# A change to a kernel

A Trainium2 kernel in raw Bass for eight cores. Each change is traced through the code before it is run; then its result is given, and at the end why.

## The inputs

The reference program's inputs, by name, type and shape, before any split over the cores:

~~~text
L0_attn_hidden_states: float32 [8, 4096, 1024]
L0_attn_q_w: float32 [1024, 1024]
L0_attn_k_w: float32 [256, 1024]
L0_attn_v_w: float32 [256, 1024]
L0_attn_o_w: float32 [1024, 1024]
L0_attn_dw_r: float32 [1024, 1, 7]
L0_attn_pw_r: float32 [1024, 1024]
L0_attn_dw_i: float32 [1024, 1, 7]
L0_attn_pw_i: float32 [1024, 1024]
L0_attn_gate_w: float32 [1024, 1024]
L0_attn_alpha_raw: float32 [1]
L0_ffn_w_fc: float32 [4096, 1024]
L0_ffn_b_fc: float32 [4096]
L0_ffn_w_proj: float32 [1024, 4096]
L0_ffn_b_proj: float32 [1024]
~~~

## The kernel

This version passes the check below. Parts that the changes do not touch are left out, as marked.

~~~python
import numpy as np
import ml_dtypes
import concourse.bass as bass
import concourse.mybir as mybir
from concourse.bass_utils import run_bass_kernel_spmd
from concourse.alu_op_type import AluOpType
from contextlib import ExitStack
F32 = mybir.dt.float32
BF16 = mybir.dt.bfloat16
I32 = mybir.dt.int32
I16 = mybir.dt.int16
AF = mybir.ActivationFunctionType
AX = mybir.AxisListType
N_TOK = 4096
D = 1024
C = 64
KS = 7
HID = 4096
NSUB = 32
NT = 16
TT = 256
NG = 4
LR = 29
LI = 28
NL = (LR, LI)
EXPMASK = 0x7F800000
RS_K = float(257 << 23)
RS_KH = float(257 << 7)
ABS_SC = 1.0 - 2.0 ** -9
TINY = 1e-37
# ... lines 31 to 65 left out
SEQ = list(range(16, 32)) + list(range(16))
NSEQ = 32
def build_program():
    nc = bass.Bass("TRN2", target_bir_lowering=False,
                   dynamic_dma_scratch_size=16384)
    def din(name, shape, dtype):
        return nc.dram_tensor(name, list(shape), dtype, kind="ExternalInput").ap()
# ... lines 73 to 92 left out
    out_h = nc.dram_tensor("out", [N_TOK, D], F32, kind="ExternalOutput").ap()
    hg_s = nc.dram_tensor("hg_s", [16, 116, 2048], BF16, kind="Internal").ap()
    lo_s = nc.dram_tensor("lo_s", [4, 128, D], BF16, kind="Internal").ap()
    wfc_s = nc.dram_tensor("wfc_s", [16, 128, 2048], BF16, kind="Internal").ap()
    wpj_s = nc.dram_tensor("wpj_s", [16, 128, 2048], BF16, kind="Internal").ap()
    es = ExitStack()
    def sem(name):
        return es.enter_context(nc.semaphore("s_" + name))
# ... lines 101 to 153 left out
    s_gbc = sem("s_gbc")
    t_pw = sem("t_pw")
    v_h = sem("v_h")
    t_y = sem("t_y")
    wst_ld = [sem("wst_ld%d" % k) for k in range(4)]
    wq_st = [sem("wq_st%d" % k) for k in range(3)]
    wf_ld = [sem("wf_ld%d" % k) for k in range(4)]
    wp_ld = sem("wp_ld")
    v_wfree = sem("v_wfree")
    v_wq = sem("v_wq")
    t_wtr = sem("t_wtr")
    s_wev = sem("s_wev")
    xa_ld = sem("xa_ld")
    v_xfree = sem("v_xfree")
    v_xq = sem("v_xq")
    t_xtr = sem("t_xtr")
    s_xev = sem("s_xev")
    t_fc = sem("t_fc")
    s_gelu = sem("s_gelu")
    s_ab = sem("s_ab")
    v_ab = sem("v_ab")
    s_xn = sem("s_xn")
    v_int = sem("v_int")
    v_hq = sem("v_hq")
    t_pjc = sem("t_pjc")
    v_y = sem("v_y")
    s_th = sem("s_th")
    v_u = sem("v_u")
    v_vf = sem("v_vf")
    x2_ld = [sem("x2_ld0"), sem("x2_ld1")]
    v_out = sem("v_out")
    out_st = [sem("out_st0"), sem("out_st1")]
    t_last = sem("t_last")
    b_ld = sem("b_ld")
    def sb(name, shape, dtype, stack):
        return stack.enter_context(nc.sbuf_tensor(name, list(shape), dtype))
    I128b = sb("I128b_sb", (128, 128), BF16, es)
    rstd_t = sb("rstd_t", (128, NSUB), F32, es)
    nmr_t = sb("nmr_t", (128, NSUB), F32, es)
    bfc_t = sb("bfc_t", (128, 32), F32, es)
    psA = es.enter_context(nc.psum_tensor("psA", [128, 2048], F32))
    psB = es.enter_context(nc.psum_tensor("psB", [128, 2048], F32))
    Wv = sb("Wv_sb", (128, 128), BF16, es)
    es_f = ExitStack()
    WfcT = sb("WfcT", (128, 16 * 2048), BF16, es_f)
    WpjT = sb("WpjT", (128, 16 * 2048), BF16, es_f)
    h_t = sb("h_t", (128, 32 * TT), F32, es_f)
    hq_t = sb("hq_t", (128, 32 * TT), BF16, es_f)
    ab_t = sb("ab_t", (128, 3 * 512), BF16, es_f)
    acc_t = sb("acc_t", (128, 512), BF16, es_f)
    Hm = sb("Hm", (128, D), BF16, es_f)
    xa_t = sb("xa_t", (128, 1024), F32, es_f)
    xqT_t = sb("xqT_t", (128, 8 * TT), BF16, es_f)
    x2_t = [sb("x2_t%d" % k, (128, 1024), F32, es_f) for k in range(2)]
    es_th = ExitStack()
    th_t = sb("th_t", (128, 1024), F32, es_th)
    es_th.close()
    xi_t = sb("xi_t", (128, 1024), BF16, es_f)
    rsb_t = sb("rsb_t", (128, 256), BF16, es_f)
    scb_t = sb("scb_t", (128, 256), BF16, es_f)
    am32 = sb("am32", (128, 32), F32, es_f)
    sc32 = sb("sc32", (128, 32), BF16, es_f)
    th_pad = sb("th_pad", (128, 208), F32, es_f)
    bpj_t = sb("bpj_t", (128, 1024), F32, es_f)
    es_f.close()
    esM = ExitStack()
    cp_r = []
    cp_i = []
    for k in range(2):
        cp_r.append(sb("cp_r%d" % k, (128, 8 * 16 * LR), BF16, esM))
        cp_i.append(sb("cp_i%d" % k, (128, 8 * 16 * LI), BF16, esM))
    dwdg = sb("dwdg", (128, 112 * 128), BF16, esM)
    Hbr = sb("Hbr", (128, 8 * 16 * LR), BF16, esM)
    Fp = sb("Fp_sb", (128, 128), BF16, esM)
    es_pw = ExitStack()
    pwr = sb("pwr_sb", (128, 8 * D), BF16, es_pw)
    pwi = sb("pwi_sb", (128, 8 * D), BF16, es_pw)
    es_pw.close()
    QT = sb("QT", (128, 8 * 512), BF16, esM)
    KT = sb("KT", (128, 2 * 512), BF16, esM)
    V1 = sb("V1", (128, 16 * 65), BF16, esM)
    Pex = sb("Pex", (128, 2 * 1536), BF16, esM)
    PT = sb("PT", (128, 1536), BF16, esM)
    Ob = sb("Ob", (128, 512), BF16, esM)
    Lo = sb("Lo", (128, 4 * D), BF16, esM)
    mx = sb("mx", (128, 16), F32, esM)
    nb = sb("nb", (128, 16), F32, esM)
    rc = sb("rc", (128, 8), F32, esM)
    at_pad = sb("at_pad", (128, 464), F32, esM)
    gow = sb("gow", (128, 8 * D), BF16, esM)
    Hbi = sb("Hbi", (128, 8 * 16 * LR), BF16, esM)
    Hg = sb("Hg", (128, 4 * D), BF16, esM)
    gbc = sb("gbc", (128, D), F32, esM)
    g32 = sb("g32", (128, D), F32, esM)
    Ghl = sb("Ghl", (128, D), BF16, esM)
    GmT = sb("GmT", (128, 8 * 64), BF16, esM)
    XlTb = sb("XlTb", (128, 8 * 512), BF16, esM)
    es_q = ExitStack()
    qwA = sb("qwA_sb", (128, 8 * D), BF16, es_q)
    es_q.close()
    xt = sb("xt", (128, 4096), F32, esM)
    xnb_t = sb("xnb_t", (128, 2048), BF16, esM)
    kvw = sb("kvw_sb", (128, 16 * 256), BF16, esM)
    wab = sb("wab", (128, 2048), BF16, esM)
    bns = sb("bns", (128, 24), F32, esM)
    mv = sb("mv", (128, 4), F32, esM)
    cst = sb("cst", (128, 4), F32, esM)
    wam = sb("wam", (128, 64), F32, esM)
    wrs = sb("wrs", (128, 64), I32, esM)
    wsc = sb("wsc", (128, 64), BF16, esM)
    wa16 = sb("wa16", (128, 64), BF16, esM)
    NegI = sb("NegI_sb", (128, 128), BF16, esM)
    maskb = sb("maskb", (128, 128), BF16, esM)
    Sel = sb("Sel_sb", (128, 16 * LR), BF16, esM)
    dw_t = sb("dw_t", (128, 112), F32, esM)
    alpha_t = sb("alpha_t", (128, 1), F32, esM)
    alpha_th = sb("alpha_th", (128, 1), F32, esM)
    alpha_sg = sb("alpha_sg", (128, 1), F32, esM)
    m_pad = sb("m_pad", (128, 261), F32, esM)
    wst = sb("wst", (128, 2 * 2048), F32, esM)
    wq = sb("wq", (128, 2 * 2048), BF16, esM)
    esM.close()
    def OT(col, w):
        return qwA.ap()[:, col:col + w]
    def qw_ap(k, col):
        return qwA.ap()[:, D * k + col:D * k + col + 128]
    XL2 = kvw
    def bankA(k, w=512):
        return psA.ap()[:, 512 * k:512 * k + w]
    def bankB(k, w=512):
        return psB.ap()[:, 512 * k:512 * k + w]
    def half(t, k):
        return t.ap()[:, 1024 * (k % 2):1024 * (k % 2) + 1024]
    def quarter(t, k):
        return t.ap()[:, 1024 * (k % 4):1024 * (k % 4) + 1024]
    def dft_slot(n):
        lo = 0 if n < 8 and n % 2 == 1 else 1024
        return psB.ap()[:, lo:lo + 1024]
    def y_slot(n):
        ps = psA if n >= NSUB - 4 else psB
        return ps.ap()[:, 1024 * (n % 2):1024 * (n % 2) + 1024]
    def dwdg_ap(comp, j, dblk):
        off = 128 * (dblk + 8 * (j + 7 * comp))
        return dwdg.ap()[:, off:off + 128]
    def wslot(n):
        return n % 2 if n < 18 else (n - 18) % 4
    def wstage(n):
        k = wslot(n)
        if k < 2:
            return wst.ap()[:, 2048 * k:2048 * k + 2048]
        return (Hg if k == 2 else XlTb).ap().bitcast(F32)
    def wloads(n):
        return sum(1 for m in range(n + 1) if wslot(m) == wslot(n))
    def qslot(n):
        return n % 2 if n < 16 else (n - 14) % 3
    def wqs(n):
        k = qslot(n)
        if k == 2:
            return xnb_t.ap()
        return wq.ap()[:, 2048 * k:2048 * k + 2048]
    def wstored(n):
        return sum(1 for m in range(n) if qslot(m) == qslot(n))
    def wait_all_stored(e, k):
        e.wait_ge(wq_st[k], 16 * sum(1 for m in range(NSEQ) if qslot(m) == k))
    def wabs(n):
        return g32.ap().bitcast(BF16) if n % 2 else wab.ap()
    def wsrc(u):
        if u >= 16:
            return wfcP_h[128 * (u - 16):128 * (u - 15), :]
        return wpjP_h[128 * u:128 * u + 128, :]
    def wdst(u):
        if u >= 16:
            return wfc_s[u - 16]
        return wpj_s[u]
    def blk3(ap):
        return ap.rearrange("p (nb k) -> p nb k", k=32)
    def bc32(ap):
        return ap.unsqueeze(2).broadcast_to([128, 32, 32])
    def tok3(ap, w):
        return ap.rearrange("p (t k) -> p t k", k=w)
    NCST = 8
    def sync_program(e):
        e.dma_start(out=quarter(xt, 0), in_=x_h[0:128, :]).then_inc(x_ld[0], 16)
        e.dma_start(out=Fp.ap(), in_=Fp_h).then_inc(fp_ld, 16)
        e.dma_start(out=quarter(xt, 1), in_=x_h[128:256, :]).then_inc(x_ld[1], 16)
        e.dma_start(out=quarter(xt, 2), in_=x_h[256:384, :]).then_inc(x_ld[2], 16)
        e.dma_start(out=quarter(xt, 3), in_=x_h[384:512, :]).then_inc(x_ld[3], 16)
        e.dma_start(out=I128b.ap(), in_=I128b_h).then_inc(cst_ld, 16)
        e.dma_start(out=bfc_t.ap(), in_=bfcP_h).then_inc(cst_ld, 16)
        e.dma_start(out=Wv.ap(), in_=Wv_h).then_inc(cst_ld, 16)
        e.dma_start(out=NegI.ap(), in_=NegI_h).then_inc(cst_ld, 16)
        e.dma_start(out=maskb.ap(), in_=mask_h).then_inc(cst_ld, 16)
        e.dma_start(out=Sel.ap()[0:65, :], in_=Sel_h).then_inc(cst_ld, 16)
        e.dma_start(out=dw_t.ap(), in_=dw_h).then_inc(cst_ld, 16)
        e.dma_start(out=alpha_t.ap(), in_=alpha_h).then_inc(cst_ld, 16)
        for n in range(4, 12):
            load_xt(e, n)
        load_wu(e, 0)
        e.wait_ge(gw_ld, 16)
        load_wu(e, 1)
        for g in range(4):
            m = 4 * g
            load_wu(e, m + 2)
            load_xt(e, 8 * g + 12)
            load_xt(e, 8 * g + 13)
            store_wu(e, m)
            load_xt(e, 8 * g + 14)
            load_xt(e, 8 * g + 15)
            load_wu(e, m + 3)
            store_wu(e, m + 1)
            load_xt(e, 8 * g + 16)
            load_xt(e, 8 * g + 17)
            load_wu(e, m + 4)
            store_wu(e, m + 2)
            load_xt(e, 8 * g + 18)
            load_xt(e, 8 * g + 19)
            load_wu(e, m + 5)
            store_wu(e, m + 3)
        load_wu(e, 18)
        store_wu(e, 16)
        load_wu(e, 19)
        store_wu(e, 17)
        load_wu(e, 20)
        store_wu(e, 18)
        load_wu(e, 21)
        e.wait_ge(t_conv, 64)
        e.wait_ge(t_pw, 32)
        for b in range(4):
            for n in (19 + 2 * b, 20 + 2 * b):
                load_wu(e, n + 3)
                store_wu(e, n)
            for m in range(4 * b, 4 * b + 4):
                e.wait_ge(wq_st[m % 2], 16 * (m // 2 + 1))
            e.dma_start(out=WfcT.ap()[:, 8192 * b:8192 * b + 8192].rearrange(
                "p (u x) -> p u x", u=4), in_=wfc_s[4 * b:4 * b + 4].rearrange(
                "u p x -> p u x")).then_inc(wf_ld[b], 16)
        for n in range(27, NSEQ):
            load_wu(e, n + 3)
            store_wu(e, n)
        load_x(e, 0)
        load_x(e, 1)
        load_x(e, 2)
        for mt in range(4):
            e.wait_ge(s_lo, mt + 1)
            e.dma_start(out=lo_s[mt], in_=Lo.ap()[:, D * mt:D * mt + D]).then_inc(lo_st, 16)
        wait_all_stored(e, 1)
        e.dma_start(out=bpj_t.ap(), in_=bpj_h).then_inc(b_ld, 16)
        e.wait_ge(v_wfree, NSEQ)
        load_x2(e, 0)
        load_x2(e, 1)
        for p in range(2):
            e.wait_ge(hg_st[p], 16 * 8)
        e.wait_ge(lo_st, 16 * 4)
        e.wait_ge(t_fc, 1)
        load_hm(e, 0)
        load_x(e, 3)
        for i in range(NT):
            if i + 2 < NT:
                load_x(e, 2 * i + 4)
            if i >= 1:
                n = 2 * i - 2
                load_hm(e, n + 1)
                store_out(e, n)
                load_x2(e, n + 2)
                load_hm(e, n + 2)
                store_out(e, n + 1)
                load_x2(e, n + 3)
            if i + 2 < NT:
                load_x(e, 2 * i + 5)
        load_hm(e, NSUB - 1)
        store_out(e, NSUB - 2)
        store_out(e, NSUB - 1)
        e.wait_ge(out_st[0], 16 * NSUB // 2)
        e.wait_ge(out_st[1], 16 * NSUB // 2)
    def load_hm(e, n):
        k, a = n // 2, n % 2
        if n >= 1:
            e.wait_ge(t_y, n)
        rows = Hm.ap()
        e.dma_start(out=rows[0:58, :], in_=hg_s[k, 58 * a:58 * a + 58, 0:D]) \
            .then_inc(hm_ld, 16)
        for h in range(2):
            c = 2 * a + h
            e.dma_start(out=rows[58 + 28 * h:86 + 28 * h, :],
                        in_=hg_s[k, 29 * c:29 * c + 28, D:2 * D]).then_inc(hm_ld, 16)
        r0 = 64 * ((n // 4) % 2) + 8 * (n % 4)
        mt = n // 8
        e.dma_start(out=rows[114:122, :], in_=lo_s[mt, r0:r0 + 8, :]).then_inc(hm_ld, 16)
        for h in range(2):
            q0 = r0 + 32 + 4 * h + 1
            e.dma_start(out=rows[122 + 3 * h:125 + 3 * h, :], in_=lo_s[mt, q0:q0 + 3, :]) \
                .then_inc(hm_ld, 16)
    def load_xt(e, n):
        if n < NSUB:
            e.wait_ge(s_xnb, n - 3)
            e.dma_start(out=quarter(xt, n), in_=x_h[128 * n:128 * n + 128, :]) \
                .then_inc(x_ld[n % 4], 16)
    def load_wu(e, n):
        if n >= NSEQ:
            return
        if n == 20:
            e.wait_ge(hg_st[0], 16 * 8)
            e.wait_ge(hg_st[1], 16 * 8)
        elif n == 21:
            e.wait_ge(v_xl2, 1)
        elif n >= 22:
            e.wait_ge(v_wfree, n - 3)
        elif n >= 2:
            e.wait_ge(v_wfree, n - 1)
        e.dma_start(out=wstage(n), in_=wsrc(SEQ[n])).then_inc(wst_ld[wslot(n)], 16)
    def store_wu(e, n):
        u = SEQ[n]
        if u >= 16:
            e.wait_ge(s_wev, u - 15)
        else:
            e.wait_ge(v_wq, n + 1)
        e.dma_start(out=wdst(u), in_=wqs(n)).then_inc(wq_st[qslot(n)], 16)
    def load_x(e, n):
        if n == 0:
            e.wait_ge(v_wfree, NSEQ - 1)
        else:
            e.wait_ge(v_xfree, n)
        e.dma_start(out=xa_t.ap(), in_=x_h[128 * n:128 * n + 128, :]).then_inc(xa_ld, 16)
    def load_x2(e, n):
        if n >= NSUB:
            return
        if n >= 2:
            e.wait_ge(out_st[n % 2], 16 * (n // 2))
        e.dma_start(out=x2_t[n % 2].ap(), in_=x_h[128 * n:128 * n + 128, :]) \
            .then_inc(x2_ld[n % 2], 16)
    def store_out(e, n):
        e.wait_ge(v_out, n + 1)
        e.dma_start(out=out_h[128 * n:128 * n + 128, :], in_=x2_t[n % 2].ap()) \
            .then_inc(out_st[n % 2], 16)
    def load_w(e, dst, src, w, sm):
        e.dma_start(out=dst.rearrange("p (k o) -> p k o", o=w),
                    in_=src.rearrange("(k p) o -> p k o", p=128)).then_inc(sm, 16)
    def pool_rstd(e, n):
        e.wait_ge(v_var, n + 1)
        e.tensor_tensor(rstd_t.ap()[:, n:n + 1], rstd_t.ap()[:, n:n + 1],
                        cst.ap()[:, 1:2], op=AluOpType.pow).then_inc(p_rstd, 1)
    def gpsimd_program(e):
        e.wait_ge(v_cst, 1)
        for n in range(8):
            pool_rstd(e, n)
            if n == 3:
                load_w(e, pwr.ap(), pwrT_h, D, pwr_ld)
                load_w(e, gow.ap(), gwT_h, D, gw_ld)
        load_w(e, pwi.ap(), pwiT_h, D, pwi_ld)
        e.wait_ge(cst_ld, 16 * NCST)
        for dblk in range(4):
            for j in range(KS):
                c = dblk + 8 * (j + KS)
                last = e.tensor_scalar(dwdg_ap(1, j, dblk), I128b.ap(),
                                       dw_t.ap()[:, c:c + 1], None, op0=AluOpType.mult)
            last.then_inc(p_dw, 1)
        for g in range(4):
            if g < 3:
                for n in range(8 * g + 8, 8 * g + 12):
                    pool_rstd(e, n)
            for q in range(4):
                if g < 3 and q < 2:
                    pool_rstd(e, 8 * g + 2 * q + 12)
                    pool_rstd(e, 8 * g + 2 * q + 13)
                if g == 3 and q == 0:
                    e.wait_ge(t_gate, 4)
                    load_w(e, gow.ap(), owT_h, D, ow_ld)
                if g == 1 and q == 0:
                    load_w(e, kvw.ap()[:, 0:2048], kwT_h, 256, kv_ld)
                    load_w(e, kvw.ap()[:, 2048:4096], vwT_h, 256, kv_ld)
                if g == 2 and q == 3:
                    e.wait_ge(s_xnb, NSUB)
                    load_w(e, qwA.ap(), qwT_h, D, qw_ld)
        e.wait_ge(t_op, 4)
        e.wait_ge(hg_st[0], 16 * 8)
        e.wait_ge(hg_st[1], 16 * 8)
        e.wait_ge(lo_st, 16 * 4)
        for k in range(3):
            wait_all_stored(e, k)
        for b in range(4):
            e.dma_start(out=WpjT.ap()[:, 8192 * b:8192 * b + 8192].rearrange(
                "p (u x) -> p u x", u=4), in_=wpj_s[4 * b:4 * b + 4].rearrange(
                "u p x -> p u x")).then_inc(wp_ld, 16)
    def pe_dft(e, n):
        e.wait_ge(s_xnb, n + 1)
        if n >= 2:
            e.wait_ge(s_ev, n if n >= 8 else n - 1)
        if n >= 8:
            e.wait_ge(s_gbc, 4 * (n // 8 - 1) + (n % 8) // 2 + 1)
        sl = dft_slot(n)
        for dblk in range(8):
            last = e.matmul(sl[:, 128 * dblk:128 * dblk + 128],
                            half(xnb_t, n)[:, 128 * dblk:128 * dblk + 128],
                            Fp.ap(), start=True, stop=True)
        last.then_inc(t_dft, 1)
    def pe_qkv(e):
        e.wait_ge(s_ev, NSUB)
        e.wait_ge(s_wev, 16)
        e.wait_ge(s_conv, 64)
        e.wait_ge(s_gbc, 16)
        e.wait_ge(v_h, 32)
        e.wait_ge(qw_ld, 16)
        for i in range(8):
            if i >= 4:
                e.wait_ge(s_q, i - 3)
            for k in range(8):
                last = e.matmul(bankA(i % 4), qw_ap(k, 128 * i),
                                XlTb.ap()[:, 512 * k:512 * k + 512],
                                start=(k == 0), stop=(k == 7))
            last.then_inc(t_q, 1)
        e.wait_ge(kv_ld, 32)
        for i in range(2):
            for k in range(8):
                last = e.matmul(bankB(i), kvw.ap()[:, 256 * k + 128 * i:256 * k + 128 * i + 128],
                                XlTb.ap()[:, 512 * k:512 * k + 512],
                                start=(k == 0), stop=(k == 7))
            last.then_inc(t_k, 1)
        for cm in range(4):
            for k in range(8):
                last = e.matmul(bankB(2 + cm // 2)[:, 256 * (cm % 2):256 * (cm % 2) + 256],
                                XlTb.ap()[:, 512 * k + 128 * cm:512 * k + 128 * cm + 128],
                                kvw.ap()[:, 2048 + 256 * k:2048 + 256 * k + 256],
                                start=(k == 0), stop=(k == 7))
            if cm % 2 == 1:
                last.then_inc(t_v, 1)
    def pe_gate(e, g):
        e.wait_ge(gw_ld, 16)
        e.wait_ge(v_gm, g + 1)
        if g >= 1:
            e.wait_ge(v_h, 8 * g)
        if g == 0:
            e.wait_ge(s_wev, 1)
        for hf in range(2):
            for k in range(8):
                last = e.matmul(bankB(hf)[0:64, :], GmT.ap()[:, 64 * k:64 * k + 64],
                                gow.ap()[:, D * k + 512 * hf:D * k + 512 * hf + 512],
                                start=(k == 0), stop=(k == 7))
        last.then_inc(t_gate, 1)
    def pe_scores(e, b):
        comp, tp = b // 4, b % 4
        if b == 0:
            e.wait_ge(s_q, 8)
            e.wait_ge(v_k, 2)
        else:
            e.wait_ge(s_exp, b)
        for hb in range(4):
            i = 2 * tp + hb // 2
            r = slice(64 * (hb % 2), 64 * (hb % 2) + 64)
            bk = bankA(hb)
            qa = 512 * i + 256 * comp
            ka = 512 * (i // 4) + 256 * comp
            e.matmul(bk[:, 0:128], QT.ap()[r, qa:qa + 128], KT.ap()[r, ka:ka + 128],
                     start=True, stop=False)
            e.matmul(bk[:, 0:128], I128b.ap(), maskb.ap(), start=False, stop=True)
            e.matmul(bk[:, 128:384], QT.ap()[r, qa + 128:qa + 256], KT.ap()[r, ka:ka + 256],
                     start=True, stop=False)
            last = e.matmul(bk[:, 256:384], I128b.ap(), maskb.ap(), start=False, stop=True)
        last.then_inc(t_sc, 1)
    def pe_ptr(e, b):
        e.wait_ge(s_exp, b + 1)
        if b == 0:
            e.wait_ge(v_k, 2)
        else:
            e.wait_ge(s_pt, b)
        for z in range(12):
            last = e.transpose(psB.ap().bitcast(BF16)[:, 128 * z:128 * z + 128],
                               Pex.ap()[:, 1536 * (b % 2) + 128 * z:
                                        1536 * (b % 2) + 128 * z + 128], I128b.ap())
        last.then_inc(t_tr, 1)
    def pe_pv(e, b):
        comp, tp = b // 4, b % 4
        e.wait_ge(s_pt, b + 1)
        if b == 0:
            e.wait_ge(v_v, 2)
            e.wait_ge(v_one, 1)
        else:
            e.wait_ge(s_ot, b)
        for hb in range(4):
# ... lines 632 to 643 left out
    def pe_otr(e, b):
        e.wait_ge(v_ob, b + 1)
        for qh in range(2):
            for i2 in range(2):
                c = 2 * (512 * (2 + qh) + 384) + 128 * i2
                last = e.transpose(psB.ap().bitcast(BF16)[:, c:c + 128],
                                   Ob.ap()[:, 256 * qh + 128 * i2:256 * qh + 128 * i2 + 128],
                                   I128b.ap())
        last.then_inc(t_ot, 1)
# ... lines 653 to 673 left out
    def pe_conv(e, g, z):
# ... lines 675 to 678 left out
        if g == 0:
            if comp == 0:
                e.wait_ge(v_dw, dblk + 1)
            elif dblk < 4:
                e.wait_ge(p_dw, dblk + 1)
            else:
                e.wait_ge(s_dw, dblk - 3)
        if z == 0:
# ... lines 687 to 689 left out
        L = NL[comp]
        src = (cp_r if comp == 0 else cp_i)[g % 2].ap().rearrange(
            "p (k c l) -> p k c l", k=8, l=L)[:, dblk, :, :]
        dst = bankA(n % 2)[:, 0:16 * LR].rearrange("p (c l) -> p c l", l=LR)
# ... lines 694 to 697 left out
    def pe_gbc(e, k):
        g, q = k // 4, k % 4
        e.wait_ge(v_ghl, g + 1)
        if k >= 1:
            e.wait_ge(s_gbc, k)
        e.wait_ge(s_ev, min(8 * g + 8 + 2 * q, NSUB))
        for hf in range(2):
            last = e.matmul(bankB(2 + hf)[0:116, :], Sel.ap()[0:65, 116 * q:116 * q + 116],
                            Ghl.ap()[0:65, 512 * hf:512 * hf + 512], start=True, stop=True)
        last.then_inc(t_gbc, 1)
    def pe_pw(e, k, comp):
        hb = Hbr if comp == 0 else Hbi
        pw = pwr if comp == 0 else pwi
        ps = psA.ap()[0:116, 1024:2048] if comp == 0 else psB.ap()[0:116, 0:1024]
        e.wait_ge(s_conv, 16 * (k // 4) + 8 * comp + 8)
        e.wait_ge(pwr_ld if comp == 0 else pwi_ld, 16)
        if k % 4 == 0 and comp == 1:
            e.wait_ge(s_gate, k // 4 + 1)
# ... lines 716 to 725 left out
    def pe_irfft(e, n):
        e.wait_ge(hm_ld, 96 * (n + 1))
        if n < NSUB - 4:
            e.wait_ge(v_u, n + 1)
        elif n < NSUB - 2:
            e.wait_ge(s_gelu, 16 * NT)
        else:
            e.wait_ge(v_vf, n - 1)
        for hf in range(2):
            last = e.matmul(y_slot(n)[:, 512 * hf:512 * hf + 512], Wv.ap(),
                            Hm.ap()[:, 512 * hf:512 * hf + 512], start=True, stop=True)
        last.then_inc(t_y, 1)
    def tensor_program(e):
# ... lines 739 to 742 left out
        for g in range(4):
# ... lines 744 to 749 left out
            for q in range(4):
                k = 4 * g + q
                n = 8 * g + 8 + 2 * q
                if g == 0 and q == 0:
                    pe_gate(e, 0)
                    pe_pw(e, k, 0)
                    pe_gbc(e, k)
                else:
                    pe_gbc(e, k)
                    pe_pw(e, k, 0)
# ... lines 760 to 783 left out
    def wtr_ps(m):
        return (psB if m % 4 == 0 else psA).ap().bitcast(BF16)[:, 0:2048]
    def pe_wtr(e, m):
        e.wait_ge(v_wq, m + 1)
        if m >= 1:
            e.wait_ge(s_wev, m)
        if m % 4 == 0 and m >= 4:
            e.wait_ge(s_gate, m // 4 + 1)
        for z in range(16):
            last = e.transpose(wtr_ps(m)[:, 128 * z:128 * z + 128],
                               wqs(m)[:, 128 * z:128 * z + 128], I128b.ap())
        last.then_inc(t_wtr, 1)
    def xtr_ps(n):
        return psB.ap() if n < 4 else psA.ap()
    def pe_xtr(e, n):
        e.wait_ge(v_xq, n + 1)
        a = n % 2
        if n in (2, 3):
            e.wait_ge(s_xev, n - 1)
        ps = xtr_ps(n)
        for s in range(8):
            last = e.matmul(ps[:, 1024 * a + 128 * s:1024 * a + 128 * s + 128],
                            xi_t.ap()[:, 128 * s:128 * s + 128], I128b.ap(),
                            start=True, stop=True)
        last.then_inc(t_xtr, 1)
# ... lines 809 to 860 left out
    def pe_ffn(e):
# ... lines 862 to 864 left out
        for i in range(NT):
# ... lines 866 to 872 left out
            if i + 2 < NT:
                e.wait_ge(s_gelu, 16 * i + 32)
                pe_xtr(e, 2 * i + 4)
            else:
                pe_irfft(e, 2 * i)
            pe_proj_chunk(e, i, 2)
            if i + 2 < NT:
                pe_xtr(e, 2 * i + 5)
            else:
                pe_irfft(e, 2 * i + 1)
            pe_proj_chunk(e, i, 3)
    def dve_scales32(e):
        e.drain()
        e.tensor_scalar_max(am32.ap(), am32.ap(), TINY)
        e.drain()
        e.tensor_scalar(am32.ap().bitcast(I32), am32.ap().bitcast(I32), EXPMASK, None,
                        op0=AluOpType.bitwise_and)
        e.drain()
        e.tensor_scalar_mul(sc32.ap(), am32.ap(), 0.125)
        e.drain()
        e.tensor_scalar(am32.ap().bitcast(I32), am32.ap().bitcast(I32), -1.0, RS_K,
                        op0=AluOpType.mult, op1=AluOpType.add)
        e.drain()
    def dve_w(e, j):
        n, part = j // 3, j % 3
        if n >= NSEQ:
            return
        u = SEQ[n]
        st = wstage(n)
        wi = wqs(n).bitcast(I16)
        rs = wrs.ap().bitcast(F32)
        wr16 = wrs.ap().bitcast(BF16)[:, 0:64]
        if u >= 16:
            red = st.rearrange("p (b k) -> p b k", k=32)
            src, dsti, dst = red, blk3(wi), blk3(wqs(n))
            scb = wsc.ap().unsqueeze(2).broadcast_to([128, 64, 32])
            rsb = rs.unsqueeze(2).broadcast_to([128, 64, 32])
        else:
            red = st.rearrange("p (j n) -> p n j", n=64)
            src, dsti, dst = tok3(st, 64), tok3(wi, 64), tok3(wqs(n), 64)
            scb = wsc.ap().unsqueeze(1).broadcast_to([128, 32, 64])
        if part == 0 and u >= 16:
            e.wait_ge(wst_ld[wslot(n)], 16 * wloads(n))
            e.tensor_reduce(wam.ap(), red, axis=AX.X, op=AluOpType.max,
                            apply_absolute_value=True)
        elif part == 0:
            e.wait_ge(s_wab, n - 15)
            a = wabs(n)
            for w in (1024, 512, 256, 128):
                e.tensor_tensor(a[:, 0:w], a[:, 0:w], a[:, w:2 * w], op=AluOpType.max)
                e.drain()
            e.scalar_tensor_tensor(wa16.ap(), a[:, 0:64], TINY, a[:, 64:128],
                                   op0=AluOpType.max, op1=AluOpType.max).then_inc(v_wab, 1)
        elif part == 1 and u < 16:
            e.drain()
            e.tensor_scalar(wa16.ap().bitcast(I16), wa16.ap().bitcast(I16), 0x7F80, None,
                            op0=AluOpType.bitwise_and)
            e.drain()
            e.tensor_scalar_mul(wsc.ap(), wa16.ap(), 0.125)
            e.tensor_scalar(wr16.bitcast(I16), wa16.ap().bitcast(I16), -1.0, RS_KH,
                            op0=AluOpType.mult, op1=AluOpType.add)
            e.drain()
            if wstored(n):
                e.wait_ge(wq_st[qslot(n)], 16 * wstored(n))
            e.tensor_tensor(dsti, src, wr16.unsqueeze(1).broadcast_to([128, 32, 64]),
                            op=AluOpType.mult).then_inc(v_wfree, 1)
        elif part == 1:
            e.drain()
            e.tensor_scalar_max(wam.ap(), wam.ap(), TINY)
            e.drain()
            e.tensor_scalar(wam.ap().bitcast(I32), wam.ap().bitcast(I32), EXPMASK, None,
                            op0=AluOpType.bitwise_and)
            e.drain()
            e.tensor_scalar_mul(wsc.ap(), wam.ap(), 0.125)
            e.tensor_scalar(wrs.ap(), wam.ap().bitcast(I32), -1.0, RS_K,
                            op0=AluOpType.mult, op1=AluOpType.add)
            e.drain()
            if n >= 2:
                e.wait_ge(wq_st[qslot(n)], 16 * wstored(n))
            e.tensor_tensor(dsti, src, rsb, op=AluOpType.mult).then_inc(v_wfree, 1)
        else:
            e.drain()
            e.tensor_tensor(dst, dsti, scb, op=AluOpType.mult).then_inc(v_wq, 1)
    def dve_wu(e, n):
        for part in range(3):
            dve_w(e, 3 * n + part)
    def dve_xq(e, n):
        e.wait_ge(s_xn, n + 1)
        if n == 0:
            wait_all_stored(e, 0)
        e.tensor_reduce(am32.ap(), blk3(xa_t.ap()), axis=AX.X, op=AluOpType.max,
                        apply_absolute_value=True)
        dve_scales32(e)
        if n >= 1:
            e.wait_ge(t_xtr, n)
        xi = xi_t.ap().bitcast(I16)
        e.tensor_tensor(blk3(xi), blk3(xa_t.ap()), bc32(am32.ap()),
                        op=AluOpType.mult).then_inc(v_xfree, 1)
        e.drain()
        e.tensor_tensor(blk3(xi_t.ap()), blk3(xi), bc32(sc32.ap()),
                        op=AluOpType.mult).then_inc(v_xq, 1)
    def abp(m):
        return ab_t.ap()[:, 512 * (m % 3):512 * (m % 3) + 512]
    def dve_ab(e, i, q):
        m = 16 * i + q
        e.wait_ge(s_ab, m + 1)
        e.drain()
        e.tensor_tensor(acc_t.ap(), abp(m - 1) if q == 1 else acc_t.ap(), abp(m),
                        op=AluOpType.max).then_inc(v_ab, 1)
    def dve_hscales(e):
# ... lines 983 to 994 left out
    def dve_hq(e, i, c):
        sl = slice(2048 * c, 2048 * c + 2048)
        if i >= 1:
            e.wait_ge(t_pjc, 4 * i - 4 + c + 1)
        hi = hq_t.ap()[:, sl].bitcast(I16)
        e.tensor_tensor(tok3(hi, TT), tok3(h_t.ap()[:, sl], TT),
                        rsb_t.ap().unsqueeze(1).broadcast_to([128, 8, TT]),
                        op=AluOpType.mult).then_inc(v_int, 1)
        e.drain()
        e.tensor_tensor(tok3(hq_t.ap()[:, sl], TT), tok3(hi, TT),
                        scb_t.ap().unsqueeze(1).broadcast_to([128, 8, TT]),
                        op=AluOpType.mult).then_inc(v_hq, 1)
    def psy(n):
        return psB.ap()[:, 1024 * (n % 2):1024 * (n % 2) + 1024]
    def dve_y(e, n):
        if n >= NSUB - 2:
            e.wait_ge(t_last, n - NSUB + 3)
        else:
            e.wait_ge(t_pjc, 4 * (n // 2) + 4)
        e.scalar_tensor_tensor(psy(n), psy(n), 0.5, bpj_t.ap(), op0=AluOpType.mult,
                               op1=AluOpType.add).then_inc(v_y, 1)
    def dve_u(e, n):
        e.wait_ge(s_th, n + 1)
        e.scalar_tensor_tensor(th_t.ap(), th_t.ap(), 1.0, psy(n), op0=AluOpType.add,
                               op1=AluOpType.mult).then_inc(v_u, 1)
        e.drain()
    def dve_t1(e, n):
        e.wait_ge(t_y, n + 1)
        e.wait_ge(x2_ld[n % 2], 16 * (n // 2 + 1))
        e.scalar_tensor_tensor(y_slot(n), x2_t[n % 2].ap(), rstd_t.ap()[:, n:n + 1], y_slot(n),
                               op0=AluOpType.mult, op1=AluOpType.add)
        e.drain()
    def dve_v(e, n):
        e.scalar_tensor_tensor(th_t.ap(), y_slot(n), nmr_t.ap()[:, n:n + 1], th_t.ap(),
                               op0=AluOpType.add, op1=AluOpType.mult).then_inc(v_vf, 1)
        e.drain()
    def dve_o(e, n):
        e.tensor_tensor(x2_t[n % 2].ap(), x2_t[n % 2].ap(), th_t.ap(), op=AluOpType.add) \
            .then_inc(v_out, 1)
    def dve_ffn(e):
        for q in range(1, 16):
            dve_ab(e, 0, q)
            if q == 2:
                dve_xq(e, 2)
            if q == 9:
                dve_xq(e, 3)
            if q == 13:
                e.wait_ge(b_ld, 16)
                e.tensor_scalar_mul(bpj_t.ap(), bpj_t.ap(), 0.5)
        dve_hscales(e)
        dve_hq(e, 0, 0)
        for i in range(NT - 1):
            n = 2 * i - 2
            for q in range(16):
                if i >= 1 and q == 0:
                    dve_y(e, n)
                    dve_y(e, n + 1)
                    dve_u(e, n)
                if q >= 1:
                    dve_ab(e, i + 1, q)
                if i == 0 and q in (1, 3, 5):
                    dve_hq(e, 0, (q + 1) // 2)
                if i >= 1:
                    if q in (3, 10):
                        dve_t1(e, n + q // 10)
                    if q in (4, 11):
                        dve_v(e, n + q // 11)
                    if q in (5, 12):
                        dve_o(e, n + q // 12)
                    if q == 7:
                        dve_u(e, n + 1)
            if i + 2 < NT:
                dve_xq(e, 2 * i + 4)
            dve_hscales(e)
            dve_hq(e, i + 1, 0)
            if i + 2 < NT:
                dve_xq(e, 2 * i + 5)
            for c in range(1, 4):
                dve_hq(e, i + 1, c)
        n = NSUB - 4
        dve_t1(e, n)
        dve_y(e, n)
        dve_y(e, n + 1)
        for n in (NSUB - 4, NSUB - 3):
            if n == NSUB - 3:
                dve_t1(e, n)
            dve_u(e, n)
            dve_v(e, n)
            dve_o(e, n)
        for n in (NSUB - 2, NSUB - 1):
            dve_t1(e, n)
            dve_y(e, n)
            dve_u(e, n)
            dve_v(e, n)
            dve_o(e, n)
    def dve_nmr(e, n):
        e.wait_ge(p_rstd, n + 1)
        e.scalar_tensor_tensor(nmr_t.ap()[:, n:n + 1],
                               mv.ap()[:, 2 * (n % 2):2 * (n % 2) + 1], -1.0,
                               rstd_t.ap()[:, n:n + 1], op0=AluOpType.mult,
                               op1=AluOpType.mult).then_inc(v_st, 1)
    def dve_ln(e, n):
        lo = 12 * (n % 2)
        xs = quarter(xt, n)
        m2 = mv.ap()[:, 2 * (n % 2):2 * (n % 2) + 2]
        e.wait_ge(x_ld[n % 4], 16 * (n // 4 + 1))
        e.bn_stats(bns.ap()[:, lo:lo + 6], xs[:, 0:512])
        e.bn_stats(bns.ap()[:, lo + 6:lo + 12], xs[:, 512:1024])
        e.drain()
        e.bn_aggr(m2, bns.ap()[:, lo:lo + 12])
        e.drain()
        e.tensor_scalar_add(rstd_t.ap()[:, n:n + 1], m2[:, 1:2], 1e-5).then_inc(v_var, 1)
# ... lines 1107 to 1109 left out
            e.tensor_copy(KT.ap()[:, 512 * i:512 * i + 512], bankB(i)).then_inc(v_k, 1)
        for i in range(2):
            e.wait_ge(t_v, i + 1)
            dst = V1.ap()[:, 520 * i:520 * i + 520].rearrange(
                "p (h w) -> p h w", w=65)[:, :, 0:64]
            e.tensor_copy(dst, tok3(bankB(2 + i), 64)).then_inc(v_v, 1)
        x4 = XlTb.ap().rearrange("p (k c g r) -> p k c g r", k=8, c=2, r=32)
        y4 = XL2.ap().rearrange("p (k g c r) -> p k g c r", k=8, c=2, r=32)
        for c in range(2):
            last = e.tensor_copy(y4[:, :, :, c, :], x4[:, :, c, :, :])
        last.then_inc(v_xl2, 1)
    def dve_gm(e, g):
        e.wait_ge(s_ev, 8 * g + 8)
        if g >= 1:
            e.wait_ge(t_gate, g)
        x0 = XlTb.ap().rearrange("p (k c t m) -> p k c t m", k=8, c=2, m=4)[
            :, :, 0, 16 * g:16 * g + 16, 0]
        gm = GmT.ap().rearrange("p (k t) -> p k t", k=8)
        e.tensor_copy(gm[:, :, 0:16], x0)
        e.tensor_copy(gm[:, :, 32:48], x0).then_inc(v_gm, 1)
    def dve_ghl(e, g):
        e.wait_ge(s_gate, g + 1)
        e.tensor_tensor(Ghl.ap()[32:48, :], g32.ap()[32:48, :], Ghl.ap()[32:48, :],
                        op=AluOpType.subtract).then_inc(v_ghl, 1)
    def dve_max(e, b):
        e.wait_ge(t_sc, b + 1)
        m = mx.ap()[:, 8 * (b % 2):8 * (b % 2) + 8]
        s3 = tok3(psA.ap(), 512)
        e.tensor_reduce(m[:, 0:4], s3[:, :, 0:128], axis=AX.X, op=AluOpType.max)
        e.tensor_reduce(m[:, 4:8], s3[:, :, 128:384], axis=AX.X, op=AluOpType.max)
        e.drain()
        e.tensor_scalar_mul(nb.ap()[:, 8 * (b % 2):8 * (b % 2) + 8], m, -0.125) \
            .then_inc(v_max, 1)
    def dve_norm(e, b):
        e.wait_ge(t_pv, b + 1)
        if b >= 1:
            e.wait_ge(t_ot, b)
        o3 = [bankB(2 + qh)[:, 0:260].rearrange("p (h w) -> p h w", w=65) for qh in range(2)]
        for qh in range(2):
            e.reciprocal(rc.ap()[:, 4 * qh:4 * qh + 4].unsqueeze(2), o3[qh][:, :, 64:65])
        e.drain()
        for qh in range(2):
            last = e.tensor_tensor(tok3(Ob.ap()[:, 256 * qh:256 * qh + 256], 64),
                                   o3[qh][:, :, 0:64],
                                   rc.ap()[:, 4 * qh:4 * qh + 4].unsqueeze(2)
                                   .broadcast_to([128, 4, 64]), op=AluOpType.mult)
        last.then_inc(v_ob, 1)
        e.drain()
    def dve_gate_h(e, k, comp):
        ps = psA.ap()[0:116, 1024:2048] if comp == 0 else psB.ap()[0:116, 0:1024]
        e.wait_ge(t_pw, 2 * k + comp + 1)
        e.wait_ge(s_gbc, k + 1)
        if k >= 2:
            e.wait_ge(hg_st[k % 2], 16 * (k // 2))
        h0 = 2 * D * (k % 2) + D * comp
        e.tensor_tensor(Hg.ap()[0:116, h0:h0 + D], ps, gbc.ap()[0:116, :],
                        op=AluOpType.mult).then_inc(v_h, 1)
    def dve_dw(e, dblk):
        for j in range(KS):
            c = dblk + 8 * j
            last = e.tensor_scalar(dwdg_ap(0, j, dblk), I128b.ap(), dw_t.ap()[:, c:c + 1],
                                   None, op0=AluOpType.mult)
        last.then_inc(v_dw, 1)
    def vector_program(e):
        e.memset(cst.ap()[:, 1:2], -0.5).then_inc(v_cst, 1)
        e.memset(XlTb.ap().rearrange("p (k c t m) -> p k c t m", k=8, c=2, m=4)
                 [:, :, 1, :, 0:1], 0.0)
        e.memset(Hbi.ap().rearrange("p (c l) -> p c l", l=LR)[:, :, LI:LR], 0.0) \
            .then_inc(v_hz, 1)
        e.memset(GmT.ap(), 0.0)
        e.memset(Ghl.ap()[64:65, :], 1.0)
        for n in range(8):
            dve_ln(e, n)
            if n == 2:
                e.wait_ge(cst_ld, 16 * NCST)
            if n >= 2:
                dve_dw(e, n - 2)
            dve_nmr(e, n)
        dve_dw(e, 6)
        dve_dw(e, 7)
        for g in range(4):
            n = 8 * g + 8
            u = 12 * g
            dve_gm(e, g)
            if g < 3:
                dve_ln(e, n)
                dve_ln(e, n + 1)
            dve_w(e, u)
            if g < 3:
                dve_nmr(e, n)
                dve_nmr(e, n + 1)
            dve_w(e, u + 1)
            dve_w(e, u + 2)
            if g < 3:
                dve_ln(e, n + 2)
                dve_ln(e, n + 3)
            dve_w(e, u + 3)
            if g < 3:
                dve_nmr(e, n + 2)
                dve_nmr(e, n + 3)
            dve_ghl(e, g)
            dve_w(e, u + 4)
            dve_w(e, u + 5)
            for q in range(4):
                k = 4 * g + q
                n = 8 * g + 2 * q + 12
                ln = g < 3 and q < 2
                if g < 3 and q == 3:
                    dve_w(e, u + 11)
                dve_gate_h(e, k, 0)
                if g == 3:
                    for p in ((6, 7), (8, 9), (10, 11, 12), (13, 14, 15))[q]:
                        dve_w(e, u + p)
                elif q == 1:
                    dve_w(e, u + 8)
                if ln:
                    dve_ln(e, n)
                    dve_ln(e, n + 1)
                if g < 3 and q in (0, 2):
                    dve_w(e, u + (6, 7, 9)[q])
                if ln:
                    dve_nmr(e, n)
                    dve_nmr(e, n + 1)
                dve_gate_h(e, k, 1)
                if g < 3 and q in (0, 2):
                    dve_w(e, u + (7, 8, 10)[q])
        dve_w(e, 52)
        dve_w(e, 53)
        dve_wu(e, 18)
        dve_wu(e, 19)
        e.wait_ge(t_q, 1)
        e.memset(V1.ap().rearrange("p (h w) -> p h w", w=65)[:, :, 64:65], 1.0) \
            .then_inc(v_one, 1)
        e.wait_ge(s_al, 1)
        e.tensor_scalar(alpha_sg.ap(), alpha_th.ap(), 0.5, 0.5, op0=AluOpType.mult,
                        op1=AluOpType.add).then_inc(v_al, 1)
        dve_kv_evac(e)
        dve_wu(e, 20)
        dve_w(e, 63)
        dve_max(e, 0)
        for b in range(8):
            if b + 1 < 8:
                dve_max(e, b + 1)
            dve_norm(e, b)
            for p in range(4):
                dve_w(e, 64 + 4 * b + p)
        dve_xq(e, 0)
        dve_xq(e, 1)
        dve_ffn(e)
    def act_xnb(e, n):
        e.wait_ge(v_st, n + 1)
        if n >= 2:
            e.wait_ge(t_dft, n - 1)
        e.activation(half(xnb_t, n), quarter(xt, n), AF.Identity,
                     bias=nmr_t.ap()[:, n:n + 1],
                     scale=rstd_t.ap()[:, n:n + 1]).then_inc(s_xnb, 1)
    def act_ev(e, n):
        e.wait_ge(t_dft, n + 1)
        g, c0 = n // 8, 2 * (n % 8)
        if g >= 2 and n % 8 == 0:
            e.wait_ge(t_conv, 16 * g - 16)
        src = dft_slot(n).rearrange("p (k c m) -> p k c m", k=8, c=2)
        hr = cp_r[g % 2].ap().rearrange("p (k c l) -> p k c l", k=8, l=LR)[:, :, c0:c0 + 2, :]
        hi = cp_i[g % 2].ap().rearrange("p (k c l) -> p k c l", k=8, l=LI)[:, :, c0:c0 + 2, :]
        xl = XlTb.ap().rearrange("p (k c t m) -> p k c t m", k=8, c=2, m=4)[
            :, :, :, 2 * n:2 * n + 2, :]
        e.copy(hr, src[:, :, :, 4:33])
        e.copy(hi, src[:, :, :, 36:64])
        e.copy(xl[:, :, 0, :, :], src[:, :, :, 0:4])
        e.copy(xl[:, :, 1, :, 1:4], src[:, :, :, 33:36]).then_inc(s_ev, 1)
    def act_exp(e, b):
        e.wait_ge(v_max, b + 1)
        if b >= 2:
            e.wait_ge(t_tr, b - 1)
        for hb in range(4):
            p0 = 1536 * (b % 2) + 384 * hb
            e.activation(Pex.ap()[:, p0:p0 + 128], bankA(hb)[:, 0:128], AF.Exp, scale=0.125,
                         bias=nb.ap()[:, 8 * (b % 2) + hb:8 * (b % 2) + hb + 1])
            last = e.activation(Pex.ap()[:, p0 + 128:p0 + 384], bankA(hb)[:, 128:384], AF.Exp,
                                scale=0.125,
                                bias=nb.ap()[:, 8 * (b % 2) + 4 + hb:8 * (b % 2) + 5 + hb])
        last.then_inc(s_exp, 1)
    def act_pt(e, b):
        e.wait_ge(t_tr, b + 1)
        if b >= 1:
            e.wait_ge(t_pv, b)
        e.copy(PT.ap(), psB.ap().bitcast(BF16)[:, 0:1536]).then_inc(s_pt, 1)
    def act_ot(e, b):
        comp, tp = b // 4, b % 4
        e.wait_ge(t_ot, b + 1)
        ot = OT(1024 * tp, 1024).rearrange("p (t g c r) -> p t g c r", t=2, g=8, c=2)
        for qh in range(2):
            c = 2 * (512 * (2 + qh) + 384)
            src = psB.ap().bitcast(BF16)[:, c:c + 256].rearrange(
                "p (t g r) -> p t g r", t=2, r=32)
            last = e.copy(ot[:, :, 4 * qh:4 * qh + 4, comp, :], src)
        last.then_inc(s_ot, 1)
    def act_conv(e, g, z):
        comp, dblk = z // 8, z % 8
        n = 16 * g + z
        L = NL[comp]
        e.wait_ge(t_conv, n + 1)
        if z == 0 and g >= 1:
            e.wait_ge(t_pw, 8 * g)
        if n == 8:
            e.wait_ge(v_hz, 1)
        dst = (Hbr if comp == 0 else Hbi).ap()[:, 16 * LR * dblk:16 * LR * dblk + 16 * LR] \
            .rearrange("p (c l) -> p c l", l=LR)[:, :, 0:L]
        src = bankA(n % 2)[:, 0:16 * LR].rearrange("p (c l) -> p c l", l=LR)[:, :, 0:L]
        e.activation(dst, src, AF.Gelu).then_inc(s_conv, 1)
    def act_wev(e, m):
        e.wait_ge(t_wtr, m + 1)
        e.copy(wqs(m), wtr_ps(m)).then_inc(s_wev, 1)
    def act_store_hg(e, k):
        e.wait_ge(v_h, 2 * k + 2)
        e.dma_start(out=hg_s[k], in_=Hg.ap()[0:116, 2048 * (k % 2):2048 * (k % 2) + 2048]) \
            .then_inc(hg_st[k % 2], 16)
    def act_gbc(e, k):
        e.wait_ge(t_gbc, k + 1)
        if k >= 1:
            act_store_hg(e, k - 1)
        e.copy(gbc.ap()[0:116, :], psB.ap()[0:116, 1024:2048]).then_inc(s_gbc, 1)
    def act_wab(e, n):
        e.wait_ge(wst_ld[wslot(n)], 16 * wloads(n))
        if n >= 18:
            e.wait_ge(v_wab, n - 17)
        if n == 17:
            e.wait_ge(v_ghl, 4)
        e.activation(wabs(n), wstage(n), AF.Abs, scale=ABS_SC).then_inc(s_wab, 1)
    def act_gate(e, g):
        e.wait_ge(t_gate, g + 1)
        if g >= 1:
            e.wait_ge(t_gbc, 4 * g)
            e.wait_ge(v_ghl, g)
        e.activation(g32.ap()[0:64, :], psB.ap()[0:64, 0:1024], AF.Tanh, scale=1.0 / 128.0)
        e.activation(Ghl.ap()[0:64, :], psB.ap()[0:64, 0:1024], AF.Tanh,
                     scale=1.0 / 128.0).then_inc(s_gate, 1)
    def act_xev(e, n):
        a = n % 2
        e.wait_ge(t_xtr, n + 1)
        for b in range(2):
            last = e.copy(tok3(xqT_t.ap(), TT)[:, 4 * b:4 * b + 4, 128 * a:128 * a + 128],
                          tok3(xtr_ps(n)[:, 1024 * a + 512 * b:1024 * a + 512 * b + 512], 128))
        last.then_inc(s_xev, 1)
    def act_gelu(e, i, q):
        e.wait_ge(t_fc, 16 * i + q + 1)
        if i >= 1:
            e.wait_ge(v_int, 4 * i - 4 + q // 4 + 1)
        for r in range(2):
            t = 2 * q + r
            last = e.activation(h_t.ap()[:, TT * t:TT * t + TT],
                                psA.ap()[:, 512 * (q % 4) + TT * r:
                                         512 * (q % 4) + TT * r + TT],
                                AF.Gelu, bias=bfc_t.ap()[:, t:t + 1])
        last.then_inc(s_gelu, 1)
    def act_ab(e, i, q):
        m = 16 * i + q
        e.wait_ge(s_gelu, m + 1)
        if m >= 3:
            e.wait_ge(v_ab, 15 * ((m - 3) // 16) + max((m - 3) % 16, 1))
        e.activation(abp(m), h_t.ap()[:, 512 * q:512 * q + 512], AF.Abs,
                     scale=ABS_SC).then_inc(s_ab, 1)
    def act_xn(e, n):
        e.wait_ge(xa_ld, 16 * (n + 1))
        e.activation(xa_t.ap(), xa_t.ap(), AF.Identity, bias=nmr_t.ap()[:, n:n + 1],
                     scale=rstd_t.ap()[:, n:n + 1]).then_inc(s_xn, 1)
    def act_th(e, n):
        e.wait_ge(v_y, n + 1)
        if n >= 1:
            e.wait_ge(v_out, n)
        e.activation(th_t.ap(), psy(n), AF.Tanh).then_inc(s_th, 1)
    def act_ffn(e):
        for q in range(16):
            act_gelu(e, 0, q)
            if q in (2, 8):
                act_xn(e, 2 + q // 8)
            if 1 <= q < 15:
                act_ab(e, 0, q - 1)
        act_ab(e, 0, 14)
        act_xev(e, 2)
        act_xev(e, 3)
        act_ab(e, 0, 15)
        for i in range(NT):
            for q in range(16):
                if i + 1 < NT:
                    act_gelu(e, i + 1, q)
                    if q >= 1:
                        act_ab(e, i + 1, q - 1)
                if 1 <= i < NT - 1 and q in (1, 7):
                    act_th(e, 2 * i - 2 + q // 7)
            if i + 1 < NT:
                act_ab(e, i + 1, 15)
            if i + 2 < NT:
# ... lines 1403 to 1488 left out
        def _(e):
            sync_program(e)
        @block.gpsimd
        def _(e):
            gpsimd_program(e)
        @block.tensor
        def _(e):
            tensor_program(e)
        @block.vector
        def _(e):
            vector_program(e)
        @block.scalar
        def _(e):
            scalar_program(e)
# ... lines 1503 to 1552 left out
~~~

## The check

Each version is built for the chip and then run in the instruction-level simulator with its race detector on. The run must end, and the outputs must be finite and agree with the reference within bounds. A version can fail by a data race, a semaphore race, a deadlock, NaN or inf, wrong values, a read of memory that it has not written, or a refusal by the build. The simulator fills memory that was never written with NaN and refuses most reads of bytes that still belong to an earlier tile.

## Change 1, to the kernel above

~~~diff
--- before.py
+++ after.py
@@ -296,7 +296,7 @@
         off = 128 * (dblk + 8 * (j + 7 * comp))
         return dwdg.ap()[:, off:off + 128]
     def wslot(n):
-        return n % 2 if n < 18 else (n - 18) % 4
+        return n % 2 if n < 22 else (n - 20) % 4
     def wstage(n):
         k = wslot(n)
         if k < 2:
@@ -387,11 +387,13 @@
             e.dma_start(out=WfcT.ap()[:, 8192 * b:8192 * b + 8192].rearrange(
                 "p (u x) -> p u x", u=4), in_=wfc_s[4 * b:4 * b + 4].rearrange(
                 "u p x -> p u x")).then_inc(wf_ld[b], 16)
-        for n in range(27, NSEQ):
+        for n in range(27, 30):
             load_wu(e, n + 3)
             store_wu(e, n)
         load_x(e, 0)
+        store_wu(e, 30)
         load_x(e, 1)
+        store_wu(e, 31)
         load_x(e, 2)
         for mt in range(4):
             e.wait_ge(s_lo, mt + 1)
@@ -451,12 +453,12 @@
     def load_wu(e, n):
         if n >= NSEQ:
             return
-        if n == 20:
+        if n == 22:
             e.wait_ge(hg_st[0], 16 * 8)
             e.wait_ge(hg_st[1], 16 * 8)
-        elif n == 21:
+        elif n == 23:
             e.wait_ge(v_xl2, 1)
-        elif n >= 22:
+        elif n >= 24:
             e.wait_ge(v_wfree, n - 3)
         elif n >= 2:
             e.wait_ge(v_wfree, n - 1)
@@ -470,7 +472,7 @@
         e.dma_start(out=wdst(u), in_=wqs(n)).then_inc(wq_st[qslot(n)], 16)
     def load_x(e, n):
         if n == 0:
-            e.wait_ge(v_wfree, NSEQ - 1)
+            e.wait_ge(v_wfree, 29)
         else:
             e.wait_ge(v_xfree, n)
         e.dma_start(out=xa_t.ap(), in_=x_h[128 * n:128 * n + 128, :]).then_inc(xa_ld, 16)
@@ -1252,8 +1254,10 @@
                 dve_max(e, b + 1)
             dve_norm(e, b)
             for p in range(4):
-                dve_w(e, 64 + 4 * b + p)
+                if 64 + 4 * b + p < 93:
+                    dve_w(e, 64 + 4 * b + p)
         dve_xq(e, 0)
+        dve_wu(e, 31)
         dve_xq(e, 1)
         dve_ffn(e)
     def act_xnb(e, n):
~~~

### Trace

1. The diff, hunk by hunk.
- `wslot`: units 0 to 21 use `n % 2`; from 22, `(n - 20) % 4`. This moves units among `wst` slots 0 and 1, `Hg` (2) and `XlTb` (3), and changes the `wst_ld` indices.
- `sync_program`: the store loop stops at 29; stores 30 and 31 move behind `load_x(0)` and `load_x(1)`.
- `load_wu`: the special waits move from 20/21 to 22/23, and the `n - 3` rule now starts at 24.
- `load_x(0)`: waits `v_wfree` 29 instead of 31.
- `vector_program`: `dve_w` 93 to 95 (unit 31) move between `dve_xq(0)` and `dve_xq(1)`.

2. Slots by hand. Units 18, 19, 20, 21 go to 0, 1, 0, 1; 22 to `Hg`, 23 to `XlTb`, 24 to 0, 25 to 1, 26 to 2, 27 to 3, 28 to 0, 29 to 1, 30 to 2, 31 to 3.
Is each slot free on reload? Load 20 waits `v_wfree` 19, which is unit 18's last read. Load 21 waits 20, which is unit 19. Load 24 waits 21 (occupant 20), load 25 waits 22 (occupant 21), load 26 waits 23 (occupant 22), load 31 waits 28 (occupant 27). Each number is exactly occupant + 1. ScalarE's read of the stage precedes it, because part 0 has `e.wait_ge(s_wab, n - 15)`.

3. First use of the borrowed buffers. Load 22 writes `Hg` after both `hg_st` reach 128, when every `Hg` row store has landed. Load 23 writes `XlTb` after `v_xl2`, which DVE raises after `t_v` 2 and on the last copy from `XlTb`; TensorE's Q, K and V matmuls complete in order before `t_v` 2. `Hg` and `XlTb` each hold 4096 BF16 columns, so the F32 view has 2048 columns, as the DMA needs.

4. Semaphore counts. `wst_ld[0]` gets units 0, 2, ..., 20 (11), then 24 and 28, so unit 28 waits 16 * 13. `wst_ld[2]` gets 22, 26, 30. `wloads` uses the same `wslot`, so waits follow the loads. Can two loads on one semaphore be in flight together? No: the `v_wfree` waits of step 2 require the earlier unit to be consumed.

5. Sync order against the other queues: load 20, store 18, load 21, then `t_conv` and `t_pw`, then 22, 19, 23, 20, and so on.
Can load 21 block? It needs unit 19 part 1, whose load came before store 17; that part's own wait is store 16 in `wq` slot 2. `dve_wu(18)` and `dve_wu(19)` stand before DVE's `wait_ge(t_q, 1)`, but their part 0 waits `s_wab` 3 and 4 from ScalarE, whose order is left out; likely it is reached.
Can load 23 block ScalarE in front of work that `v_xl2` needs? The ScalarE order is left out, but `act_wab(22)` waits `v_wab` 5, raised by unit 20 part 0, which DVE issues after `dve_kv_evac`. Everything the evacuation needs from ScalarE must therefore already precede unit 22's Abs. No cycle arises. The `WfcT` loads still follow `v_xl2`, since load 23 stands before the first.

6. Which bytes does the earlier `load_x(0)` hit? Sum of the `es_f` stack up to `xa_t`: 65536 + 65536 + 32768 + 16384 + 3072 + 1024 + 2048 = 186368. In `esM`, `wst` begins close to there too: `XlTb` ends at 149760, `xt` at 166144, `xnb_t` at 170240, `kvw` at 178432, `wab` at 182528, and with the small tiles and `m_pad` the sizes add up to 186368. So `xa_t` (186368 to 190464) and `xqT_t` (to 194560) lie about over `wst` slot 0, and `x2_t` about over slot 1.
Slot 0's last unit is 28. `v_wfree` 29 means unit 28's `tensor_tensor(dsti, src, ...)` has finished. Unit 29 is in slot 1, and `load_x2` still waits `v_wfree` 32. The new constant is exact.

7. `dve_xq(0)` before unit 31. It writes `xi_t`, `am32`, `sc32` at 202752 to 206016, mostly over `wq` slot 0. `qslot`: 29 is slot 0, 30 slot 1, 31 slot 2. `wait_all_stored(e, 0)` covers store 29, issued before `load_x(0)`. Slot 1 is later mostly `bpj_t`; its load follows `wait_all_stored(e, 1)`, which includes store 30.
Unit 31 uses `XlTb`, `g32`, `wa16`, `wsc`, `wrs` and `xnb_t`. None meets `xa_t`, `xi_t`, `am32` or `sc32`.

8. Do FFN writes reach unit 31's memory too early? `XlTb` (141568 to 149760) and `g32` lie in `h_t`; `wa16` in `acc_t`; `wrs` in `ab_t`, and `wsc` in `ab_t` and `acc_t`. Their writers follow `act_gelu(0, 0)`. ScalarE's input evacuation for token block 1 waits `t_xtr` 2, hence `v_xq` 2 from `dve_xq(1)`, which DVE issues after unit 31. `scalar_program` and `pe_fc` are left out, yet an FC output of 256 tokens needs both halves of `xqT_t`. WAR through `h_t` closes on that chain.

9. Store 31 reads `xnb_t` (166144 to 170240), and `dve_hq(0, 0)` writes `hq_t` from 163840 to 167936. Which wait orders them? `dve_hq` prints none for `i = 0`; `dve_hscales`, `pe_fc` and `pe_ffn` are partly left out. The Trainium skill's DMA page warns that order on one queue is not completion order, so sync issue order alone cannot be the closing argument. What the diff does to this pair is visible: store 31 is still issued before `load_x(2)` and `bpj_t`, whose arrivals DVE awaits before `dve_hscales`, and any full-count wait on `wq_st[2]` can still be met. No printed line exposes a new ordering gap; the explicit closing line is unseen. `WpjT` over `Hg` is closed in print: gpsimd waits all three `wq_st`.

10. Deadlock near the end. DVE: unit 30 part 2 (j = 92), then `dve_xq(0)` waits `s_xn` 1, which needs `load_x(0)`, which needs `v_wfree` 29 and the issue of store 29 (`v_wq` 30). Both lie behind. Unit 31 then needs `s_wab` 16: load 31 was issued before store 28, and `act_wab(31)` needs `v_wab` 14 (unit 29).
Could ScalarE hold `act_wab(31)` behind `act_xn(1)` or the first input evacuation? In the passing code those needed `dve_xq(0)`, itself behind unit 31, so that order would already have hung; the Abs precedes them.
Sync: store 30 needs `v_wq` 31, before `dve_xq(0)`. `load_x(1)` needs `v_xfree` 1. Store 31 needs `v_wq` 32, with no dependence on `load_x(2)`. `load_x(2)` needs `v_xfree` 2 from `dve_xq(1)`, which needs `load_x(1)` only. The order agrees with DVE's.

11. DVE neighbours and parts. The guard `< 93` drops exactly p = 1, 2, 3 at b = 7, and `dve_wu(e, 31)` issues 93, 94, 95 once each. Parts 1 and 2 start with `e.drain()`, and each fold in part 0 drains. `dve_xq(1)` starts on `xa_t` and `am32`, which unit 31 leaves alone. Unit 31 has u = 15, so it uses no PSUM.

12. Forecast. The riskiest new access is the load into `xa_t` while units 29 to 31 are still pending; `e.wait_ge(v_wfree, 29)` closes it, because slot 0's last unit is 28. The remaining doubt is store 31 against `hq_t`, whose closing line is unseen but whose relative order the change keeps. The version should pass.

Verdict before the run: it passes the check (chance of passing: 87 in 100).

### Result

The version passed the check.

## Why change 1 passed

A near version read memory that it had not written, or went out of bounds:

~~~text
RuntimeError: Attempt to read data for sbuf tensor wst (id: 78) accessed memory that's potentially conflicting with
  - xi_t (line 189, 
~~~

From that version to this one:

~~~diff
--- before.py
+++ after.py
@@ -297,5 +297,5 @@
         return dwdg.ap()[:, off:off + 128]
     def wslot(n):
-        return n % 2 if n < 18 else (n - 18) % 4
+        return n % 2 if n < 22 else (n - 20) % 4
     def wstage(n):
         k = wslot(n)
@@ -454,10 +454,10 @@
         if n >= NSEQ:
             return
-        if n == 20:
+        if n == 22:
             e.wait_ge(hg_st[0], 16 * 8)
             e.wait_ge(hg_st[1], 16 * 8)
-        elif n == 21:
+        elif n == 23:
             e.wait_ge(v_xl2, 1)
-        elif n >= 22:
+        elif n >= 24:
             e.wait_ge(v_wfree, n - 3)
         elif n >= 2:
@@ -473,5 +473,5 @@
     def load_x(e, n):
         if n == 0:
-            e.wait_ge(v_wfree, NSEQ - 1)
+            e.wait_ge(v_wfree, 29)
         else:
             e.wait_ge(v_xfree, n)
~~~

The change puts unit 31 after `dve_xq(e, 0)`, so its stage is read after FFN tiles have been written over the old pool. The new `wslot` keeps this right: units 30 and 31 get (30 - 20) % 4 = 2 and 3, which are `Hg` and `XlTb`. The last units in `wst` are 28 and 29. `store_wu(e, 29)` stands before `load_x(e, 0)` on the sync queue and waits `v_wq` 30, so every `wst` read has ended before `xa_t` is loaded. `xi_t` is written later still.

The near version kept `(n - 18) % 4`. There unit 30 sits in slot 0 and unit 31 in slot 1 of `wst`. With the same DVE order, unit 31 reads `wst` after `dve_xq(e, 0)` has written `xi_t`. The message names a read of `wst` and `xi_t`; it does not name the unit, but unit 31's is the only `wst` read that this order puts after that write.

The rule comes from the message and the check's statement: most reads of memory taken by another tile are refused under the old name. The printed sizes alone add up to 186368 to 202752 for `wst` and to 202752 for the start of `xi_t`, but a sum of sizes leaves out any gap between tiles. The message is cut after `xi_t` and says "potentially". `x2_t` cannot be meant: unit 31's slot 1 lies about over it, but `load_x2` waits `v_wfree` 32. Likely the end of `wst` slot 1 shares bytes with the start of `xi_t`; no run prints the addresses.

The trace in hindsight. The forecast was right. Step 7 decided it: unit 31 uses `XlTb`, `g32` and `xnb_t`, none of which meets `xa_t` or `xi_t`; step 2 gave the slots.

Step 12 is false in "while units 29 to 31 are still pending": `store_wu(e, 29)` precedes `load_x(0)` and waits `v_wq` 30, so only units 30 and 31 are pending, as step 10 had. Step 10 is too narrow in "which needs `load_x(1)` only": `dve_xq(1)` also waits `t_xtr` 1 before it raises `v_xfree`, and it stands behind unit 31 on DVE; the run shows that both are met.

Steps 5, 8, 9 and 10 touch left-out lines; step 9 left open what orders store 31 before `dve_hq(0, 0)`. The pass shows that the simulator reported nothing on that pair and that the ScalarE order does not hang. It proves neither for the chip.

To carry over. When work on a staging buffer is moved past the first write of a later phase's tiles, list which stage slot each moved unit reads and check that the slot lies away from the tiles already written. Count the store waits ahead of the reload on the same queue too.
